# A change to a kernel

A Trainium2 kernel in raw Bass. Each change is traced through the code before it is run; then its result is given, and at the end why.

## The kernel

This version passes the check below. Parts that the changes do not touch are left out, as marked.

~~~python
import concourse.bass as bass
from concourse import mybir
from contextlib import ExitStack
NB = 2
C = 128
H = W = 16
N = H * W
NT = N // 128
CQ = C // 8
HEADS, D = 8, 16
QUAD = 32
HG = C // QUAD
NG = HEADS // HG
EMB = 64
HID = 2 * C
TAPS = 9
# ... lines 17 to 19 left out
EPS_GN, EPS_LN = 1e-6, 1e-5
# ... lines 21 to 32 left out
    for name, width in pack:
# ... lines 34 to 36 left out
def build(nc, x, pack_a, pack_b, pack_c, taps, out):
# ... lines 38 to 41 left out
    with ExitStack() as ctx:
        def sb(name, shape):
            return ctx.enter_context(nc.sbuf_tensor(name, shape, fp32))
# ... lines 45 to 52 left out
        def A(name):
            return wa[:, at_a[name][0]:at_a[name][1]]
        def B(name):
            return wb[:, at_b[name][0]:at_b[name][1]]
        def K(name):
            return wc[:, at_c[name][0]:at_c[name][1]]
        ident = A("ident")
        tapw = sb("tapw", [128, TAPS * C])
        convw = sb("convw", [128, TAPS, C])
        wg = sb("wg", [128, 3 * C])
        wpvT = sb("wpvT", [128, C])
        bias0 = sb("bias0", [128, 1])
# ... lines 65 to 70 stand in the diff
        w2g = sb("w2g", [128, 2, C])
        warm = sb16("warm", [128, 512])
        gelu_first = sb("gelu_first", [128, 1])
        mhalf = sb("mhalf", [128, 4])
        def per_batch(name, shape):
            return [sb(f"{name}_{b}", shape) for b in range(NB)]
        x0 = per_batch("x0", [128, N])
        st0 = per_batch("st0", [128, 6])
        mv0 = sb("mv0", [128, NB, 2])
        gs0 = sb("gs0", [128, NB, 2])
        nm0, ve0, rstd0, a0, nb0 = (sb(name, [128, NB]) for name in ("nm0", "ve0", "rstd0", "a0", "nb0"))
# ... lines 82 to 111 left out
        p2 = [sb(f"p2_{i}", [128, NT, N]) for i in range(P2_RING)]
        pT2 = [sb(f"pT2_{i}", [128, NT, N]) for i in range(PT2_RING)]
        rb2, o2 = per_batch("rb2", [128, N]), per_batch("o2", [128, N])
# ... lines 115 to 121 stand in the diff
        vprod = [p2[n // NT][:, n % NT, :].rearrange("p (h w) -> p h w", h=H) for n in range(TAPS - 1)]
        kacc = per_batch("kacc", [128, 2, H, W])
        kc = per_batch("kc", [128, N])
        nmk, sumk, rsk = per_batch("nmk", [128, 1]), per_batch("sumk", [128, 1]), per_batch("rsk", [128, 2])
        ek, ekT = per_batch("ek", [128, N]), per_batch("ekT", [128, NT, C])
        v3 = per_batch("v3", [128, NT, C])
        mq, sq, rq = (per_batch(n, [128, NT, HEADS]) for n in ("mq", "sq", "rq"))
# ... lines 129 to 137 stand in the diff
        LA, LB, LC, LD = (bank[6], bank[4]), (bank[3], bank[7]), (bank[2], bank[0]), (bank[5], bank[1])
        STEPS = NB * HEADS
        def head_of(u):
# ... lines 141 to 143 left out
        CENTRE_FIRST = [(0, 0), (0, -1)] + [(dy, dx) for dy in (-1, 0, 1) for dx in (-1, 0, 1) if (dy, dx) not in ((0, 0), (0, -1))]
        def tap(name, dy, dx):
            return K(name)[:, 3 * (dy + 1) + dx + 1:3 * (dy + 1) + dx + 2]
# ... lines 147 to 149 left out
        NAMES = """a2_in warm_set vec a_in x0_in x1_in b_in c_in tap_in zeroed mhalf_set wg_done conv_w wpv_p wpv_w bias0_w gbv_w outw_c w1g_w w1c_w
            w2g_w w1m_p w2m_p w2c_w gin0_d g0_p ve0_d rstd0_d hn0_d q0_p k0_p v0_p q0_d k0_d v0_d s0_p max0_d e0_d
            rs0_d t0_p pT0_d rb0_p rb0_d pv0_p x1_d qk1_p v1_p q1_d k1_d v1_d s1_p max1_d e1_d rs1_d t1_p
# ... lines 153 to 160 stand in the diff
        @block.sync
        def _(sp):
            sp.dma_start(x0[0][:, :], x[0].rearrange("c h w -> c (h w)")).then_inc(s["x0_in"], 16)
# ... lines 164 to 169 left out
            for part in range(PARTS):
                for n, places in enumerate((slice(PARTS * part, min(PARTS * (part + 1), PAIRS)), slice(part, PAIRS, PARTS))):
                    if part < PARTS - 1:
                        sp.wait_ge(s["part_d"], 2 * part + n + 1)
                    else:
                        sp.wait_ge(s["parts_d"], n + 1)
                    rows = stacks_dram[n].rearrange("h d j n -> (h d) j n")[:, places, :]
                    copies = len(range(PAIRS)[places])
                    sp.dma_start(rows, parts2[n][:, part:part + 1, :].broadcast_to([128, copies, N])).then_inc(s["spilled"], 16)
            sp.wait_ge(s["spilled"], 16 * 2 * PARTS)
# ... lines 180 to 182 left out
            for b in range(NB):
                sp.wait_ge(s["y_d"], b + 1)
                sp.dma_start(out[b].rearrange("c h w -> c (h w)"), y[b][:, :]).then_inc(s["stored"], 16)
            sp.wait_ge(s["stored"], 16 * NB)
        @block.gpsimd
        def _(pool):
            nc.gpsimd.memset(mhalf[:, :], -0.5).then_inc(s["mhalf_set"], 1)
            for b in range(NB):
                for dx in range(3):
                    nc.gpsimd.memset(fsh[dx][b][:, :, :], 0.0).then_inc(s["zeroed"], 1)
# ... lines 193 to 201 stand in the diff
            pool.wait_ge(s["c_in"], 16)
            nc.gpsimd.tensor_scalar(w1g[:, :], K("w1T"), A("ff_g1"), 1.0, ALU.mult, ALU.mult).then_inc(s["w1g_w"], 1)
            for j in range(2):
                nc.gpsimd.tensor_scalar(w2g[:, j, :], tiles(K("w2T"))[:, j, :], A("ff_g2")[:, j:j + 1], 1.0,
                                        ALU.mult, ALU.mult).then_inc(s["w2g_w"], 1)
            nc.gpsimd.tensor_scalar(wg[:, :], K("w1x1T"), A("norm_g"), 1.0, ALU.mult, ALU.mult).then_inc(s["wg_done"], 1)
            pool.wait_ge(s["wg_done"], 1)
            pool.wait_ge(s["tap_in"], 16)
            for t in range(TAPS):
                nc.gpsimd.tensor_tensor(convw[:, t, :], wg[:, C:2 * C], tapw[:, t * C:(t + 1) * C], ALU.mult).then_inc(s["conv_w"], 1)
            for u in range(HEADS):
                b, h = head_of(u)
                pool.wait_ge(s["q2_d"], 1)
                nc.gpsimd.tensor_scalar(qh2[:, h, :], q2[b][:, :], B("headcol")[:, h:h + 1], 1.0,
                                        ALU.mult, ALU.mult).then_inc(s["qh2_d"], 1)
# ... lines 217 to 223 stand in the diff
                def stage(b):
                    for n in range(first, last):
                        (oy, ox), (iy, ix) = shifted(*CENTRE_FIRST[n])
                        pool.wait_ge(s["vprod_d"], TAPS * b + n + 1)
                        if n > 1:
                            pool.wait_ge(s["vsum_d"], (TAPS - 1) * b + n - 1)
                        nc.gpsimd.tensor_add(vacc[b][:, oy, ox], vacc[b][:, oy, ox], vprod[n - 1][:, iy, ix]).then_inc(s["vsum_d"], 1)
                return stage
            def rs2_widen(b):
                pool.wait_ge(s["rs2_d"], b + 1)
                nc.gpsimd.tensor_copy(rsx2[b][:, :, :, :], rsum2[b][:, :, :].unsqueeze(3).broadcast_to([128, NT, HEADS, D])).then_inc(s["rsx2_d"], 1)
# ... lines 235 to 238 left out
        def _(act):
# ... lines 240 to 245 left out
            def k0_evac(b):
                act.wait_ge(s["k0_p"], b + 1)
                nc.scalar.activation(k0[b][:, :], bank[4 * b + 1][:, 0:N], ACT.Identity, bias=A("bk0")).then_inc(s["k0_d"], 1)
            def v0_evac(b):
                act.wait_ge(s["v0_p"], b + 1)
                nc.scalar.activation(v0[b][:, :, :], tiles(bank[4 * b + 2], 4)[:, 0:NT, :], ACT.Copy).then_inc(s["v0_d"], 1)
            def exps0(b):
                exps(b, bank[4 * b + 3], p0, nmax[b][:, 0:NT], psums[b][:, 0:NT], s["max0_d"], s["e0_d"])
            def p0T_evac(b):
                act.wait_ge(s["t0_p"], b + 1)
                nc.scalar.activation(pT0[b][:, :, :], tiles(bank[4 * b]), ACT.Copy).then_inc(s["pT0b_d"], 1)
            def rb0_evac(b):
                act.wait_ge(s["rb0_p"], b + 1)
                nc.scalar.activation(rb0[b][:, :], bank[4 * b + 1][:, 0:N], ACT.Copy).then_inc(s["rb0_d"], 1)
            def k1_evac(b):
                act.wait_ge(s["qk1_p"], b + 1)
                nc.scalar.activation(k1[b][:, :], bank[4 * b][QUAD:2 * QUAD, 0:N], ACT.Identity, bias=A("bk1")[0:QUAD, :]).then_inc(s["k1_d"], 1)
            def v1_evac(b):
                act.wait_ge(s["v1_p"], b + 1)
                nc.scalar.activation(v1[b][:, :, :], tiles(bank[4 * b + 3], 4)[:, 0:NT, :], ACT.Copy, scale=A("gpam")).then_inc(s["v1_d"], 1)
            def exps1(b):
                exps(b, bank[4 * b + 2], p1, nmax[b][:, NT:2 * NT], psums[b][:, NT:2 * NT], s["max1_d"], s["e1_d"])
            def p1T_evac(b):
                act.wait_ge(s["t1_p"], b + 1)
                nc.scalar.activation(pT1[b][:, :, :], tiles(bank[4 * b]), ACT.Copy).then_inc(s["pT1b_d"], 1)
            def rb1_evac(b):
                act.wait_ge(s["rb1_p"], b + 1)
                nc.scalar.activation(rb1[b][:, :], bank[4 * b + 1][:, 0:N], ACT.Copy).then_inc(s["rb1_d"], 1)
            def pamT_evac(b):
                act.wait_ge(s["pamT_p"], b + 1)
                nc.scalar.activation(pamT[b][:, :, :], tiles(bank[4 * b], 4)[:, 0:NT, :], ACT.Copy).then_inc(s["pamT_d"], 1)
            def energy_exp(b):
                act.wait_ge(s["min_d"], b + 1)
                nc.scalar.activation(ce[b][:, :], bank[4 * b + 1][:, 0:C], ACT.Exp, bias=cmin[b][:, :], scale=-1.0,
# ... lines 280 to 286 stand in the diff
                act.wait_ge(s["v2_zeroed"], b + 1)
                heads = tiles(bank[4 * b + 2], 4)[:, 0:NT, :].rearrange("p t (i e d) -> p t i e d", i=HG, e=NG)
                padded = v2[b][:, :, :].rearrange("p t (g i e d) -> p t g i e d", g=NG, i=HG, e=NG)
                for g in range(NG):
                    nc.scalar.activation(padded[:, :, g, :, g, :], heads[:, :, :, g, :], ACT.Copy).then_inc(s["v2_d"], 1)
# ... lines 292 to 299 left out
            def head_evac(u):
# ... lines 301 to 303 left out
                nc.scalar.activation(pT2[u % PT2_RING][:, :, :], tiles(bank[4 + u % T2_BANKS]), ACT.Copy).then_inc(s["pT2o_d"], 1)
            def rb2_evac(b):
                act.wait_ge(s["rb2_p"], b + 1)
                nc.scalar.activation(rb2[b][:, :], LA[b][:, 0:N], ACT.Copy).then_inc(s["rb2_d"], 1)
            def rs2_widen(b):
                act.wait_ge(s["rs2_d"], b + 1)
                nc.scalar.activation(rsx2[b][:, :, :, :], rsum2[b][:, :, :].unsqueeze(3).broadcast_to([128, NT, HEADS, D]),
                                     ACT.Copy).then_inc(s["rsx2_d"], 1)
            def shift_edges(b):
                act.wait_ge(s["f_d"], b + 1)
                act.wait_ge(s["zeroed"], 3 * NB)
                nc.scalar.activation(fsh[0][b][:, 1:H + 1, 1:W], fsh[1][b][:, 1:H + 1, 0:W - 1], ACT.Copy).then_inc(s["f0_d"], 1)
                nc.scalar.activation(fsh[2][b][:, 1:H + 1, 0:W - 1], fsh[1][b][:, 1:H + 1, 1:W], ACT.Copy).then_inc(s["f2_d"], 1)
            def v_products(first, last):
                def stage(b):
                    act.wait_ge(s["v1x1_p"], b + 1)
                    act.wait_ge(s["t2_p"], STEPS)
                    for n in range(first, last):
                        if b and n:
                            act.wait_ge(s["vsum_d"], n)
                        dst = vprod[n - 1] if n else vacc[b][:, :, :]
                        nc.scalar.activation(dst, LC[b][:, 0:N].rearrange("p (h w) -> p h w", h=H), ACT.Copy,
                                             scale=tap("vdw", *CENTRE_FIRST[n])).then_inc(s["vprod_d"], 1)
                return stage
# ... lines 328 to 330 left out
            def k_exp(b):
# ... lines 332 to 334 left out
            def ekT_evac(b):
                act.wait_ge(s["ekT_p"], b + 1)
                nc.scalar.activation(ekT[b][:, :, :], tiles(LB[b], 4)[:, 0:NT, :], ACT.Copy).then_inc(s["ekT_d"], 1)
            def v3_evac(b):
                act.wait_ge(s["v3_p"], b + 1)
                nc.scalar.activation(v3[b][:, :, :], tiles(LD[b], 4)[:, 0:NT, :], ACT.Copy).then_inc(s["v3_d"], 1)
            def qT_evac(b):
                act.wait_ge(s["qT_p"], b + 1)
                nc.scalar.activation(qT[b][:, :], LB[b][:, 0:N], ACT.Copy).then_inc(s["qT_d"], 1)
# ... lines 344 to 352 stand in the diff
            def gelu(b):
                act.wait_ge(s["rs5_d"], b + 1)
                act.wait_ge(s["h_p"], b + 1)
                for t in range(NT):
                    nc.scalar.activation(h3[b][:, t, :], tiles(LD[b])[:, t, :], ACT.Gelu,
                                         scale=rs3[b][:, 2, t:t + 1]).then_inc(s["h_d"], 1)
# ... lines 359 to 367 stand in the diff
                for n, src in enumerate((q2[1], k2[1])):
                    nc.scalar.activation(parts2[n][:, 0, :], src[:, :], ACT.Copy).then_inc(s["part_d"], 1)
            def second_parts(b):
# ... lines 371 to 377 stand in the diff
            for u in range(STEPS + LAG):
                if u >= LAG and (u - LAG) % 2:
                    head_evac(u - LAG)
                if u < STEPS:
                    head_exps(u)
                if u == 0:
# ... lines 384 to 395 stand in the diff
            counts = {}
            def vec_done(name):
                counts.setdefault(name, []).append(sum(len(c) for c in counts.values()) + 1)
            def vec_at(name, nth):
                return counts[name][nth - 1]
            def vec_last(name):
                return counts[name][-1]
            def norm_stats(b, n, src, ready, ve_d, count):
                for t in range(NT):
                    dve.wait_ge(ready, count(t))
                    nc.vector.bn_stats(st3[b][:, n, t, :], src(t)).then_inc(s["vec"], 1)
# ... lines 407 to 416 stand in the diff
            nc.vector.memset(warm[:, :], 0.0).then_inc(s["warm_set"], 1)
            for b in range(NB):
                dve.wait_ge(s[f"x{b}_in"], 16)
                nc.vector.bn_stats(st0[b][:, :], x0[b][:, :]).then_inc(s["vec"], 1)
                vec_done("st0")
            for b in range(NB):
                dve.wait_ge(s["vec"], vec_at("st0", b + 1))
                nc.vector.bn_aggr(mv0[:, b, :], st0[b][:, :]).then_inc(s["vec"], 1)
                vec_done("mv0")
            for b in range(NB):
                dve.wait_ge(s["vec"], vec_at("mv0", b + 1))
                nc.vector.scalar_tensor_tensor(mv0[:, b, 1:2], mv0[:, b, 0:1], mv0[:, b, 0:1], mv0[:, b, 1:2],
                                               ALU.mult, ALU.add).then_inc(s["gin0_d"], 1)
            dve.wait_ge(s["g0_p"], 1)
            nc.vector.tensor_copy(gs0[:, :, :].rearrange("p b m -> p (b m)"), bank[0][:, 0:2 * NB]).then_inc(s["vec"], 1)
            vec_done("g0")
            dve.wait_ge(s["vec"], vec_at("g0", 1))
            nc.vector.scalar_tensor_tensor(nm0[:, :], gs0[:, :, 0], -1.0, gs0[:, :, 0], ALU.mult, ALU.mult).then_inc(s["vec"], 1)
            vec_done("nm0")
            dve.wait_ge(s["vec"], vec_at("nm0", 1))
            nc.vector.scalar_tensor_tensor(ve0[:, :], gs0[:, :, 1], EPS_GN, nm0[:, :], ALU.add, ALU.add).then_inc(s["ve0_d"], 1)
            dve.wait_ge(s["rstd0_d"], 1)
            nc.vector.tensor_scalar_mul(a0[:, :], rstd0[:, :], A("gamma")).then_inc(s["vec"], 1)
            vec_done("a0")
            dve.wait_ge(s["vec"], vec_at("a0", 1))
            for b in range(NB):
                nc.vector.scalar_tensor_tensor(nb0[:, b:b + 1], a0[:, b:b + 1], gs0[:, b, 0:1], A("beta"),
                                               ALU.mult, ALU.subtract).then_inc(s["vec"], 1)
                vec_done("nb0")
            for b in range(NB):
                dve.wait_ge(s["vec"], vec_at("nb0", b + 1))
                nc.vector.tensor_scalar(hn0[b][:, :], x0[b][:, :], a0[:, b:b + 1], nb0[:, b:b + 1],
                                        ALU.mult, ALU.subtract).then_inc(s["hn0_d"], 1)
            dve.wait_ge(s["wpv_p"], 1)
            nc.vector.tensor_copy(wpvT[:, :], bank[3][:, 0:C]).then_inc(s["wpv_w"], 1)
            nc.vector.tensor_add(bias0[:, :], bank[3][:, C:C + 1], A("bp0")).then_inc(s["bias0_w"], 1)
            def q0_evac(b):
                dve.wait_ge(s["q0_p"], b + 1)
                nc.vector.tensor_scalar(q0[b][:, :], bank[4 * b][:, 0:N], A("bq0"), float(C) ** -0.5,
                                        ALU.add, ALU.mult).then_inc(s["q0_d"], 1)
            def xb0_sum(b):
                dve.wait_ge(s["bias0_w"], 1)
                nc.vector.tensor_scalar_add(xb0[b][:, :], x0[b][:, :], bias0[:, :]).then_inc(s["vec"], 1)
# ... lines 460 to 465 left out
            def p0T_evac(b):
                dve.wait_ge(s["t0_p"], b + 1)
                nc.vector.tensor_copy(pT0[b][:, :, :], tiles(bank[4 * b])).then_inc(s["pT0_d"], 1)
            def centre_ff_1(b):
                dve.wait_ge(s["w1m_p"], 1)
                nc.vector.tensor_sub(w1c[:, :], w1g[:, :], bank[6][:, 0:HID]).then_inc(s["w1c_w"], 1)
            def centre_ff_2(b):
                dve.wait_ge(s["w2m_p"], 1)
# ... lines 474 to 479 stand in the diff
                nc.vector.tensor_mul(t0[b][:, :], bank[4 * b + 2][:, 0:N], rb0[b][:, :]).then_inc(s["vec"], 1)
                vec_done("n0")
                dve.wait_ge(s["vec"], vec_at("n0", b + 1))
                dve.wait_ge(s["vec"], vec_at("xb0", b + 1))
                nc.vector.tensor_add(x1[b][:, :], t0[b][:, :], xb0[b][:, :]).then_inc(s["x1_d"], 1)
            def q1_evac(b):
                dve.wait_ge(s["qk1_p"], b + 1)
                nc.vector.tensor_scalar_add(q1[b][:, :], bank[4 * b][0:QUAD, 0:N], A("bq1")[0:QUAD, :]).then_inc(s["q1_d"], 1)
            def xb1_sum(b):
                if b == 0:
                    nc.vector.tensor_mul(gbv[:, :], A("gpam"), A("bv1")).then_inc(s["gbv_w"], 1)
                    dve.wait_ge(s["gbv_w"], 1)
                dve.wait_ge(s["x1_d"], b + 1)
                nc.vector.tensor_scalar_add(xb1[b][:, :], x1[b][:, :], gbv[:, :]).then_inc(s["vec"], 1)
# ... lines 494 to 499 left out
            def p1T_evac(b):
                dve.wait_ge(s["t1_p"], b + 1)
                nc.vector.tensor_copy(pT1[b][:, :, :], tiles(bank[4 * b])).then_inc(s["pT1_d"], 1)
            def embedding_evac(b):
                dve.wait_ge(s["emb_p"], 1)
                nc.vector.tensor_scalar(qe2[:, :], bank[5][:, 0:N], D ** -0.5, None, ALU.mult).then_inc(s["vec"], 1)
                vec_done("qe2")
                nc.vector.tensor_copy(ke2[:, :], bank[5][:, N:2 * N]).then_inc(s["emb_d"], 1)
            def pam_sum(b):
                dve.wait_ge(s["pv1_p"], b + 1)
                dve.wait_ge(s["rb1_d"], b + 1)
                nc.vector.tensor_mul(t1[b][:, :], bank[4 * b + 3][:, 0:N], rb1[b][:, :]).then_inc(s["vec"], 1)
                vec_done("n1")
                dve.wait_ge(s["vec"], vec_at("n1", b + 1))
# ... lines 514 to 523 left out
                nc.vector.tensor_scalar(outws[:, 1:2], outws[:, 0:1], -1.0 / C, None, ALU.mult).then_inc(s["vec"], 1)
                vec_done("outw_neg")
                dve.wait_ge(s["vec"], vec_at("outw_neg", 1))
                nc.vector.tensor_scalar_add(outwc[:, :], outwc[:, :], outws[:, 1:2]).then_inc(s["outw_c"], 1)
# ... lines 528 to 627 left out
            def q_max(b):
                dve.wait_ge(s["q3_p"], b + 1)
                q = tiles(LA[b], 4)[:, 0:NT, :].rearrange("p t (h d) -> p t h d", h=HEADS)
                nc.vector.tensor_reduce(mq[b][:, :, :], q, AX.X, ALU.max).then_inc(s["vec"], 1)
                vec_done("mq")
                dve.wait_ge(s["vec"], vec_at("mq", b + 1))
                nc.vector.tensor_tensor(qs[b][:, :, :, :], q, heads(mq, b), ALU.subtract).then_inc(s["qs_d"], 1)
            def q_norm(b):
# ... lines 636 to 638 left out
                dve.wait_ge(s["vec"], vec_at("sq", b + 1))
                nc.vector.reciprocal(rq[b][:, :, :], sq[b][:, :, :]).then_inc(s["vec"], 1)
                vec_done("rq")
                dve.wait_ge(s["vec"], vec_at("rq", b + 1))
                nc.vector.tensor_tensor(qn[b][:, :, :, :], eq[b][:, :, :, :], heads(rq, b), ALU.mult).then_inc(s["qn_d"], 1)
            def k_sums(b):
# ... lines 645 to 647 left out
                dve.wait_ge(s["vec"], vec_at("rkr", b + 1))
                nc.vector.tensor_scalar(rsk[b][:, 1:2], rsk[b][:, 0:1], D ** -0.5, None, ALU.mult).then_inc(s["vec"], 1)
                vec_done("rk")
            def context(b):
                dve.wait_ge(s["ctx_p"], b + 1)
                dve.wait_ge(s["vec"], vec_at("rk", b + 1))
                nc.vector.scalar_tensor_tensor(cm[b][:, :], LC[b][:, 0:C], rsk[b][:, 1:2], K("headmask"),
                                               ALU.mult, ALU.mult).then_inc(s["cm_d"], 1)
            def silu(b):
                dve.wait_ge(s["th_d"], b + 1)
                nc.vector.scalar_tensor_tensor(s3[b][:, :], th[b][:, :], 1.0, LA[b][:, 0:N],
                                               ALU.add, ALU.mult).then_inc(s["s3_d"], 1)
# ... lines 660 to 682 stand in the diff
                    nc.vector.tensor_sub(rest2[n][:, :], src[:, :], parts2[n][:, 0, :]).then_inc(s["rest_d"], 1)
            def third_parts(b):
                for n in range(2):
                    dve.wait_ge(s["part_d"], n + 3)
                    nc.vector.tensor_sub(parts2[n][:, 2, :], rest2[n][:, :], parts2[n][:, 1, :]).then_inc(s["parts_d"], 1)
            between = {8: head_sums, 12: o2_norm, 13: x3_sum, 14: x3_stats, 16: f_norm}
            for u in range(STEPS + LAG):
# ... lines 690 to 699 left out
                if u in between:
                    between[u](0)
            for stage, b in ((head_sums, 1), (k_taps_0, 0), (k_taps_3, 0), (o2_norm, 1), (k_taps_6, 0), (x3_sum, 1), (x3_stats, 1),
                             (k_taps_8, 0), (f_norm, 1), (q_max, 0), (k_sums, 0), (k_taps_0, 1), (q_norm, 0), (k_taps_3, 1),
# ... lines 704 to 710 stand in the diff
            def spread(dst, rows, width=128):
                return nc.tensor.transpose(dst, rows, ident)
            def transposes(dst, src, done, ready=None, count=0):
                for t in range(NT):
                    if ready is not None:
                        pe.wait_ge(ready, count + t + 1)
                    for i in range(NT):
                        last = nc.tensor.transpose(tiles(dst)[:, i, t * 128:(t + 1) * 128],
                                                   src[:, t, i * 128:(i + 1) * 128], ident)
                last.then_inc(done, 1)
            def keep_clock(n, dst):
# ... lines 722 to 732 left out
            nc.tensor.matmul(bank[3][:, C:C + 1], A("wpT0"), A("bv0"), start=True, stop=True).then_inc(s["wpv_p"], 1)
            keep_clock(2, bank[7])
            def q0_product(b):
                pe.wait_ge(s["hn0_d"], b + 1)
                nc.tensor.matmul(bank[4 * b][:, 0:N], A("wqT0"), hn0[b][:, :], start=True, stop=True).then_inc(s["q0_p"], 1)
            def k0_product(b):
                nc.tensor.matmul(bank[4 * b + 1][:, 0:N], A("wkT0"), hn0[b][:, :], start=True, stop=True).then_inc(s["k0_p"], 1)
# ... lines 740 to 745 left out
            def scores0(b):
# ... lines 747 to 749 left out
                for t in range(NT):
                    last = nc.tensor.matmul(tiles(bank[4 * b + 3])[:, t, :], q0[b][:, t * 128:(t + 1) * 128], k0[b][:, :],
                                            start=True, stop=True)
                last.then_inc(s["s0_p"], 1)
            def ff_mean_1(b):
# ... lines 755 to 757 left out
                nc.tensor.matmul(bank[6][:, 0:HID], K("cmean"), w1g[:, :], start=True, stop=True).then_inc(s["w1m_p"], 1)
            def ff_mean_2(b):
# ... lines 760 to 767 stand in the diff
                for t in range(NT):
                    last = spread(bank[4 * b + 1][:, t * 128:(t + 1) * 128], rs[b][:, t:t + 1].broadcast_to([128, 128]))
# ... lines 770 to 795 left out
            def embedding(b):
                for n, we in enumerate(("wqe", "wke")):
                    last = nc.tensor.matmul(bank[5][:, n * N:(n + 1) * N], B(we)[0:EMB, :], B("emb")[0:EMB, :], start=True, stop=True)
                last.then_inc(s["emb_p"], 1)
            def p1_transposes(b):
                transposes(bank[4 * b], p1[b], s["t1_p"], s["e1_d"], NT * b)
            def scale1(b):
                pe.wait_ge(s["rs1_d"], b + 1)
                if b == 1:
                    pe.wait_ge(s["emb_d"], 1)
# ... lines 806 to 812 left out
            def pam_transposes(b):
                pe.wait_ge(s["pam_d"], b + 1)
                for t in range(NT):
                    last = nc.tensor.transpose(bank[4 * b][:, t * C:(t + 1) * C], pam[b][:, t * 128:(t + 1) * 128], ident)
# ... lines 817 to 822 left out
                last.then_inc(s["cen_p"], 1)
            def ce_transpose(b):
                pe.wait_ge(s["ce_d"], b + 1)
                if b == 1:
                    pe.wait_ge(s["w2c_w"], 2)
                nc.tensor.transpose(bank[4 * b + 2][:, 0:C], ce[b][:, :], ident).then_inc(s["ceT_p"], 1)
            def co_product(b):
                pe.wait_ge(s["ceT_d"], b + 1)
                nc.tensor.matmul(bank[4 * b + 3][:, 0:N], ceT[b][:, :], pam[b][:, :], start=True, stop=True).then_inc(s["co_p"], 1)
            def qk2(b):
                pe.wait_ge(s["x2_d"], b + 1)
# ... lines 834 to 839 stand in the diff
                last.then_inc(s["v2_p"], 1)
            for stage, b in ((q0_product, 0), (k0_product, 0), (q0_product, 1), (k0_product, 1), (scores0, 0), (scores0, 1),
                             (v0_product, 0), (v0_product, 1), (p0_transposes, 0), (scale0, 0), (p0_transposes, 1), (scale0, 1), (mix0, 0),
                             (mix0, 1),
                             (qk1_product, 0), (v1_product, 0), (qk1_product, 1), (scores1, 0), (scores1, 1), (v1_product, 1),
                             (embedding, 0),
# ... lines 846 to 852 stand in the diff
                if u < S2_BANKS:
                    pe.wait_ge((s["q2_d"], s["k2_d"], s["v2_d"])[u], (1, 1, NG)[u])
# ... lines 855 to 890 left out
            def keep_before_rb6(b):
# ... lines 892 to 894 left out
            def column_spread(dst, rows, done):
                for t in range(NT):
                    last = spread(dst[:, t * 128:(t + 1) * 128], rows(t))
                last.then_inc(done, 1)
            def rb2_spread(b):
                pe.wait_ge(s["rsx2_d"], b + 1)
                pe.wait_ge(s["v2_d"], NG * NB)
                column_spread(LA[b], lambda t: rsx2[b][:, t, :, :].rearrange("p h d -> p (h d)"), s["rb2_p"])
            def w2_out(b):
                pe.wait_ge(s["o2_d"], b + 1)
                nc.tensor.matmul(LA[b][:, 0:N], B("wout"), o2[b][:, :], start=True, stop=True).then_inc(s["w2_p"], 1)
            def x3_transposes(b):
                pe.wait_ge(s["x3_d"], b + 1)
                for t in range(NT):
                    last = nc.tensor.transpose(LA[b][:, t * C:(t + 1) * C], x3[b][:, t * 128:(t + 1) * 128], ident)
                last.then_inc(s["x3T_p"], 1)
# ... lines 911 to 916 stand in the diff
                nc.tensor.matmul(LB[b][:, 0:N], wg[:, 0:C], fsh[1][b][:, 1:H + 1, :].rearrange("p h w -> p (h w)"),
                                 start=True, stop=True).then_inc(s["k1x1_p"], 1)
            def conv(j, first, last):
                def stage(b):
                    pe.wait_ge(s["conv_w"], TAPS)
                    for n, (dx, dy) in enumerate((dx, dy) for dx in (1, 0, 2) for dy in range(3)):
                        if not first <= n < last:
                            continue
                        if dx == 0:
                            pe.wait_ge(s["f0_d"], b + 1)
                        if dx == 2:
                            pe.wait_ge(s["f2_d"], b + 1)
                        row = dy + j * (H // NT)
                        product = nc.tensor.matmul(LA[b][:, j * C:(j + 1) * C],
                                                   fsh[dx][b][:, row:row + H // NT, :].rearrange("p h w -> p (h w)"),
                                                   convw[:, 3 * dy + dx, :], start=(n == 0), stop=(n == TAPS - 1))
                    if j == NT - 1 and last == TAPS:
                        product.then_inc(s["q3_p"], 1)
# ... lines 935 to 939 left out
            def v_transposes(b):
                pe.wait_ge(s["vsum_d"], (TAPS - 1) * (b + 1))
# ... lines 942 to 951 left out
            def ctx_product(b):
# ... lines 953 to 956 left out
                last.then_inc(s["ctx_p"], 1)
            def q_transposes(b):
                pe.wait_ge(s["qn_d"], b + 1)
                pe.wait_ge(s["ekT_d"], b + 1)
                for t in range(NT):
                    last = nc.tensor.transpose(LB[b][:, t * 128:(t + 1) * 128],
                                               qn[b][:, t, :, :].rearrange("p h d -> p (h d)"), ident)
                last.then_inc(s["qT_p"], 1)
            def o3_product(b):
                pe.wait_ge(s["cm_d"], b + 1)
                pe.wait_ge(s["qT_d"], b + 1)
                nc.tensor.matmul(LA[b][:, 0:N], cm[b][:, :], qT[b][:, :], start=True, stop=True).then_inc(s["o3_p"], 1)
            def y_products(b):
                pe.wait_ge(s["outw_c"], 1)
                pe.wait_ge(s["s3_d"], b + 1)
                for t in range(NT):
# ... lines 973 to 1001 stand in the diff
                if u < STEPS:
                    head_scores(u)
                if u == 0:
                    v2_product(1)
# ... lines 1006 to 1011 left out
                if u in between:
                    between[u](0)
            for stage, b in ((k_1x1, 0), (v_1x1, 0), (last_mix, 1), (rb2_spread, 1), (conv(0, 0, 5), 0), (w2_out, 1),
                             (conv(0, 5, 8), 0), (x3_transposes, 1), (conv(0, 8, TAPS), 0), (conv(1, 0, 7), 0),
                             (rb3_spread, 1), (conv(1, 7, TAPS), 0), (v_1x1, 1), (k_1x1, 1), (conv(0, 0, TAPS), 1),
                             (ek_transposes, 0), (conv(1, 0, TAPS), 1), (v_transposes, 0), (q_transposes, 0),
# ... lines 1018 to 1026 stand in the diff
    f = np.float32
    nf = nt = EMB // 4
    ln_x = np.concatenate([np.array([-2.0], f), np.log2(np.arange(1, H * nf, dtype=f))])
# ... lines 1030 to 1035 left out
    freq = np.broadcast_to(freq[:, :, None], (2 * nf, H, W))
    time = np.broadcast_to(time[:, None, :], (2 * nt, H, W))
    return np.concatenate([freq, time], axis=0).reshape(EMB, N)
def _layout(inputs):
# ... lines 1040 to 1065 left out
    def pack(names):
        at, width = places(names)
# ... lines 1068 to 1089 left out
~~~

## The check

Each version is built for the chip and then run in the instruction-level simulator with its race detector on. The run must end, and the outputs must be finite and agree with the reference within bounds. A version can fail by a data race, a semaphore race, a deadlock, NaN or inf, wrong values, a read of memory that it has not written, or a refusal by the build. The simulator fills memory that was never written with NaN and refuses most reads of bytes that still belong to an earlier tile. The race detector takes semaphore waits and drains, with what follows from them, as order. Queue order serves between TensorE's matmuls and transposes, except in the row-tile case below; on another engine it does not order a compute instruction's write after an earlier compute instruction's read, whatever the distance. It also counts as data races, when nothing orders them, two engines on one PSUM bank and 32-partition quadrant, reads included; two matmuls from different row tiles of one tiling mode into one bank and quadrant; and two Pool instructions in which different Q7 cores both read or both write the same 16 partitions, the cores being counted from each operand's start partition. A wait on an engine's compute instruction covers its earlier compute instructions. Most reads of SBUF or PSUM bytes last written under another tensor's name are refused, padding included.

## Change 1, to the kernel above

~~~diff
--- before.py
+++ after.py
@@ -65,6 +65,7 @@
         gbv = sb("gbv", [128, 1])
         outwc = sb("outwc", [128, C])
         outws = sb("outws", [128, 2])
+        outwgT, outwg = sb("outwgT", [128, C]), sb("outwg", [128, C])
         w1c = sb("w1c", [128, HID])
         w1g = sb("w1g", [128, HID])
         w2c = sb("w2c", [128, 2, C])
@@ -115,7 +116,6 @@
         x3, xc3 = per_batch("x3", [128, N]), per_batch("xc3", [128, N])
         st3 = per_batch("st3", [128, 4, NT, 6])
         mv3 = per_batch("mv3", [128, 4, NT, 2])
-        ve3 = per_batch("ve3", [128, 4, NT])
         rs3 = per_batch("rs3", [128, 4, NT])
         fsh = [per_batch(f"fsh{dx}", [128, H + 2, W]) for dx in range(3)]
         vacc = per_batch("vacc", [128, H, W])
@@ -129,9 +129,10 @@
         qs, eq, qn = (per_batch(n, [128, NT, HEADS, D]) for n in ("qs", "eq", "qn"))
         qT, cm = per_batch("qT", [128, N]), per_batch("cm", [128, C])
         th, s3 = per_batch("th", [128, N]), per_batch("s3", [128, N])
-        ycg, x4a, x4 = per_batch("ycg", [128, N]), per_batch("x4a", [128, N]), per_batch("x4", [128, N])
+        x3T, x4T, yT = (per_batch(n, [128, NT, C]) for n in ("x3T", "x4T", "yT"))
+        x4 = per_batch("x4", [128, N])
         h3, hT3 = per_batch("h3", [128, NT, HID]), per_batch("hT3", [128, 2, N])
-        rb4, fo, y = per_batch("rb4", [128, N]), per_batch("fo", [128, N]), per_batch("y", [128, N])
+        y = per_batch("y", [128, N])
         bank = [ctx.enter_context(nc.psum_tensor(f"bank{i}", [128, 512], fp32)) for i in range(8)]
         def tiles(t, n=NT):
             return t[:, :].rearrange("p (t c) -> p t c", t=n)
@@ -153,8 +154,8 @@
             pT1_d pT0b_d pT1b_d rb1_p rb1_d pv1_p pam_d pamT_p pamT_d cen_p min_d ce_d ceT_p ceT_d co_p x2_d q2_p k2_p v2_p
             q2_d k2_d v2_d s2_p e2_d t2_p pT2e_d pT2o_d pv2_p rs2_d qh2_d rsx2_d f0_d f2_d rb2_p rb2_d o2_d w2_p
             x3_d x3T_p ve3_d rs3_d mean3_p xc3_d rb3_p f_d k3m_d ek_d ekT_p ekT_d v3_d qs_d eq_d qn_d qT_p qT_d
-            ctx_p cm_d o3_p th_d s3_d yc_p yT_p ycg_d ve4_d rs4_d rb4_p x4_d x4T_p ve5_d rs5_d h_p h_d ve6_d
-            rs6_d rb6_p rb6_d hT_p hT_d ff_p y_d emb_p emb_d v2_zeroed table_set stored part_d rest_d parts_d spilled
+            ctx_p cm_d o3_p th_d s3_d yg_p yT_p x3T_d ve4_d rs4_d x4_d x4T_d x4t_p ve5_d rs5_d h_p h_d ve6_d
+            rs6_d hT_p hT_d ff_p yT_d yt_p y_d outwgT_w outwg_p outwg_w emb_p emb_d v2_zeroed table_set stored part_d rest_d parts_d spilled
             stacks0_in stacks1_in max2_d k1x1_p v1x1_p vprod_d vsum_d v3_p q3_p""".split()
         s = {n: sem(n) for n in NAMES}
         block = ctx.enter_context(nc.Block())
@@ -193,9 +194,6 @@
             for b in range(NB):
                 nc.gpsimd.memset(v2[b][:, :, :], 0.0).then_inc(s["v2_zeroed"], 1)
             pool.wait_ge(s["mhalf_set"], 1)
-            def inverse_root(dst, src, ready, done, b, width):
-                pool.wait_ge(ready, b + 1)
-                nc.gpsimd.tensor_tensor(dst, src, mhalf[:, 0:width], ALU.pow).then_inc(done, 1)
             pool.wait_ge(s["ve0_d"], 1)
             nc.gpsimd.tensor_tensor(rstd0[:, :], ve0[:, :], mhalf[:, 0:NB], ALU.pow).then_inc(s["rstd0_d"], 1)
             pool.wait_ge(s["a_in"], 16)
@@ -217,7 +215,10 @@
             for b in range(NB):
                 nc.gpsimd.memset(kacc[b][:, 1, :, :], 0.0).then_inc(s["zeroed"], 1)
             def root(n, ready, done):
-                return lambda b: inverse_root(rs3[b][:, n, :], ve3[b][:, n, :], ready, done, b, NT)
+                def stage(b):
+                    pool.wait_ge(ready, NT * (b + 1))
+                    nc.gpsimd.scalar_tensor_tensor(rs3[b][:, n, :], mv3[b][:, n, :, 1], EPS_LN, mhalf[:, 0:NT], ALU.add, ALU.pow).then_inc(done, 1)
+                return stage
             root3, root4 = root(0, s["ve3_d"], s["rs3_d"]), root(1, s["ve4_d"], s["rs4_d"])
             root5, root6 = root(2, s["ve5_d"], s["rs5_d"]), root(3, s["ve6_d"], s["rs6_d"])
             def v_sums(first, last):
@@ -280,7 +281,7 @@
                                      accum_out=csum[b][:, :]).then_inc(s["ce_d"], 1)
             for stage, b in ((k0_evac, 0), (k0_evac, 1), (exps0, 0), (exps0, 1), (v0_evac, 0), (rb0_evac, 0), (v0_evac, 1), (p0T_evac, 1),
                              (rb0_evac, 1), (k1_evac, 0), (v1_evac, 0), (k1_evac, 1), (exps1, 0), (exps1, 1), (v1_evac, 1), (rb1_evac, 0),
-                             (p1T_evac, 1), (rb1_evac, 1), (pamT_evac, 0), (pamT_evac, 1), (energy_exp, 0), (energy_exp, 1)):
+                             (p1T_evac, 1), (rb1_evac, 1), (pamT_evac, 0), (pamT_evac, 1), (energy_exp, 0), (energy_exp, 1), (outwg_evac, 0)):
                 stage(b)
             def v2_evac(b):
                 act.wait_ge(s["v2_p"], b + 1)
@@ -344,9 +345,15 @@
             def o3_tanh(b):
                 act.wait_ge(s["o3_p"], b + 1)
                 nc.scalar.activation(th[b][:, :], LA[b][:, 0:N], ACT.Tanh, scale=0.5).then_inc(s["th_d"], 1)
-            def yc_evac(b):
-                act.wait_ge(s["yc_p"], b + 1)
-                nc.scalar.activation(ycg[b][:, :], LC[b][:, 0:N], ACT.Copy, scale=A("out_norm_g")).then_inc(s["ycg_d"], 1)
+            def outwg_evac(b):
+                act.wait_ge(s["outwg_p"], 1)
+                nc.scalar.activation(outwg[:, :], bank[6][:, 0:C], ACT.Copy).then_inc(s["outwg_w"], 1)
+            def x3T_evac(b):
+                act.wait_ge(s["ve3_d"], NT * (b + 1))
+                nc.scalar.activation(x3T[b][:, :, :], tiles(LA[b], 4)[:, 0:NT, :], ACT.Copy).then_inc(s["x3T_d"], 1)
+            def x4_evac(b):
+                act.wait_ge(s["x4t_p"], b + 1)
+                nc.scalar.activation(x4[b][:, :], LA[b][:, 0:N], ACT.Copy).then_inc(s["x4_d"], 1)
             def gelu_table(b):
                 act.wait_ge(s["mhalf_set"], 1)
                 nc.scalar.activation(gelu_first[:, :], mhalf[:, 0:1], ACT.Gelu).then_inc(s["table_set"], 1)
@@ -359,9 +366,9 @@
             def hT_evac(b):
                 act.wait_ge(s["hT_p"], b + 1)
                 nc.scalar.activation(hT3[b][:, :, :], tiles(LC[b]), ACT.Copy).then_inc(s["hT_d"], 1)
-            def rb6_evac(b):
-                act.wait_ge(s["rb6_p"], b + 1)
-                nc.scalar.activation(rb4[b][:, :], LB[b][:, 0:N], ACT.Copy).then_inc(s["rb6_d"], 1)
+            def y_evac(b):
+                act.wait_ge(s["yt_p"], b + 1)
+                nc.scalar.activation(y[b][:, :], LB[b][:, 0:N], ACT.Copy).then_inc(s["y_d"], 1)
             def first_parts(b):
                 act.wait_ge(s["q2_d"], NB)
                 act.wait_ge(s["k2_d"], NB)
@@ -371,7 +378,7 @@
                 for n in range(2):
                     act.wait_ge(s["rest_d"], n + 1)
                     nc.scalar.activation(parts2[n][:, 1, :], rest2[n][:, :], ACT.Copy).then_inc(s["part_d"], 1)
-            between = {11: rb2_evac, 17: shift_edges}
+            between = {11: rb2_evac, 15: x3T_evac, 17: shift_edges}
             v2_evac(0)
             first_parts(1)
             second_parts(1)
@@ -384,12 +391,12 @@
                     v2_evac(1)
                 if u in between:
                     between[u](0)
-            for stage, b in ((rs2_widen, 1), (v_products(0, 4), 0), (rb2_evac, 1), (v_products(4, TAPS), 0), (k_exp, 0),
+            for stage, b in ((rs2_widen, 1), (v_products(0, 4), 0), (rb2_evac, 1), (v_products(4, TAPS), 0), (x3T_evac, 1), (k_exp, 0),
                              (shift_edges, 1), (v_products(0, 2), 1), (q_exp, 0), (v_products(2, TAPS), 1), (ekT_evac, 0),
                              (qT_evac, 0), (v3_evac, 0),
                              (k_exp, 1), (q_exp, 1), (ekT_evac, 1), (v3_evac, 1), (qT_evac, 1), (o3_tanh, 0),
-                             (o3_tanh, 1), (gelu_table, 1), (yc_evac, 0), (yc_evac, 1), (gelu, 0), (gelu, 1), (hT_evac, 0),
-                             (hT_evac, 1), (rb6_evac, 0), (rb6_evac, 1)):
+                             (o3_tanh, 1), (gelu_table, 1), (x4_evac, 0), (x4_evac, 1), (gelu, 0), (gelu, 1), (hT_evac, 0),
+                             (hT_evac, 1), (y_evac, 0), (y_evac, 1)):
                 stage(b)
         @block.vector
         def _(dve):
@@ -407,10 +414,7 @@
                     vec_done("st")
                 dve.wait_ge(s["vec"], vec_last("st"))
                 for t in range(NT):
-                    nc.vector.bn_aggr(mv3[b][:, n, t, :], st3[b][:, n, t, :]).then_inc(s["vec"], 1)
-                    vec_done("mv")
-                dve.wait_ge(s["vec"], vec_last("mv"))
-                nc.vector.tensor_scalar_add(ve3[b][:, n, :], mv3[b][:, n, :, 1], EPS_LN).then_inc(ve_d, 1)
+                    nc.vector.bn_aggr(mv3[b][:, n, t, :], st3[b][:, n, t, :]).then_inc(ve_d, 1)
             def row_max(b, scores, ready, nm, max_d):
                 dve.wait_ge(ready, b + 1)
                 nc.vector.tensor_reduce(nm, tiles(scores), AX.X, ALU.max, negate=True).then_inc(max_d, 1)
@@ -474,6 +478,7 @@
                 for j in range(2):
                     nc.vector.scalar_tensor_tensor(w2c[:, j, :], bank[6][:, HID:HID + C], -0.5, w2g[:, j, :],
                                                    ALU.mult, ALU.add).then_inc(s["w2c_w"], 1)
+                nc.vector.tensor_scalar(outwgT[:, :], bank[6][:, HID + C:HID + 2 * C], A("out_norm_g"), None, ALU.mult).then_inc(s["outwgT_w"], 1)
             def x1_sum(b):
                 dve.wait_ge(s["pv0_p"], b + 1)
                 dve.wait_ge(s["rb0_d"], b + 1)
@@ -660,23 +665,22 @@
             def y_stats(b):
                 norm_stats(b, 1, lambda t: tiles(LD[b], 4)[:, t, :], s["yT_p"], s["ve4_d"], lambda t: b + 1)
             def x4_sum(b):
-                dve.wait_ge(s["rb4_p"], b + 1)
-                dve.wait_ge(s["ycg_d"], b + 1)
-                nc.vector.tensor_mul(x4a[b][:, :], LB[b][:, 0:N], ycg[b][:, :]).then_inc(s["vec"], 1)
-                vec_done("x4a")
-                dve.wait_ge(s["vec"], vec_at("x4a", b + 1))
-                nc.vector.tensor_add(x4[b][:, :], x4a[b][:, :], x3[b][:, :]).then_inc(s["x4_d"], 1)
+                dve.wait_ge(s["rs4_d"], b + 1)
+                dve.wait_ge(s["yg_p"], b + 1)
+                dve.wait_ge(s["x3T_d"], b + 1)
+                for t in range(NT):
+                    nc.vector.scalar_tensor_tensor(x4T[b][:, t, :], tiles(LC[b], 4)[:, t, :], rs3[b][:, 1, t:t + 1], x3T[b][:, t, :],
+                                                   ALU.mult, ALU.add).then_inc(s["x4T_d"], 1)
             def x4_stats(b):
-                norm_stats(b, 2, lambda t: tiles(LA[b], 4)[:, t, :], s["x4T_p"], s["ve5_d"], lambda t: b + 1)
+                norm_stats(b, 2, lambda t: x4T[b][:, t, :], s["x4T_d"], s["ve5_d"], lambda t: NT * b + t + 1)
             def h_stats(b):
                 norm_stats(b, 3, lambda t: h3[b][:, t, :], s["h_d"], s["ve6_d"], lambda t: NT * b + t + 1)
             def y_sum(b):
                 dve.wait_ge(s["ff_p"], b + 1)
-                dve.wait_ge(s["rb6_d"], b + 1)
-                nc.vector.tensor_mul(fo[b][:, :], LA[b][:, 0:N], rb4[b][:, :]).then_inc(s["vec"], 1)
-                vec_done("fo")
-                dve.wait_ge(s["vec"], vec_at("fo", b + 1))
-                nc.vector.tensor_add(y[b][:, :], fo[b][:, :], x4[b][:, :]).then_inc(s["y_d"], 1)
+                dve.wait_ge(s["rs6_d"], b + 1)
+                for t in range(NT):
+                    nc.vector.scalar_tensor_tensor(yT[b][:, t, :], tiles(LA[b], 4)[:, t, :], rs3[b][:, 3, t:t + 1], x4T[b][:, t, :],
+                                                   ALU.mult, ALU.add).then_inc(s["yT_d"], 1)
             def rests(b):
                 for n, src in enumerate((q2[1], k2[1])):
                     dve.wait_ge(s["part_d"], n + 1)
@@ -704,7 +708,7 @@
                              (k_taps_6, 1), (k_taps_8, 1),
                              (q_max, 1), (context, 0), (k_sums, 1), (q_norm, 1), (context, 1), (silu, 0), (silu, 1),
                              (y_stats, 0), (y_stats, 1),
-                             (x4_sum, 0), (x4_sum, 1), (x4_stats, 0), (x4_stats, 1), (h_stats, 0), (h_stats, 1), (y_sum, 0), (y_sum, 1)):
+                             (x4_sum, 0), (x4_stats, 0), (x4_sum, 1), (x4_stats, 1), (h_stats, 0), (h_stats, 1), (y_sum, 0), (y_sum, 1)):
                 stage(b)
         @block.tensor
         def _(pe):
@@ -760,8 +764,13 @@
                 pe.wait_ge(s["w2g_w"], 2)
                 pe.wait_ge(s["w1c_w"], 1)
                 for j in range(2):
-                    last = nc.tensor.matmul(bank[6][:, HID:HID + C], K("cmean"), w2g[:, j, :], start=(j == 0), stop=(j == 1))
-                last.then_inc(s["w2m_p"], 1)
+                    nc.tensor.matmul(bank[6][:, HID:HID + C], K("cmean"), w2g[:, j, :], start=(j == 0), stop=(j == 1))
+                pe.wait_ge(s["outw_c"], 1)
+                nc.tensor.transpose(bank[6][:, HID + C:HID + 2 * C], outwc[:, :], ident).then_inc(s["w2m_p"], 1)
+            def outwg_transpose(b):
+                pe.wait_ge(s["w2c_w"], 2)
+                pe.wait_ge(s["outwgT_w"], 1)
+                nc.tensor.transpose(bank[6][:, 0:C], outwgT[:, :], ident).then_inc(s["outwg_p"], 1)
             def p0_transposes(b):
                 transposes(bank[4 * b], p0[b], s["t0_p"], s["e0_d"], NT * b)
             def row_scale(b, rs, rb_p):
@@ -834,6 +843,7 @@
                 for n, (wx, done) in enumerate((("wqx", s["q2_p"]), ("wkx", s["k2_p"]))):
                     nc.tensor.matmul(bank[4 * b + n][:, 0:N], B(wx), x2[b][:, :], start=True, stop=True).then_inc(done, 1)
             def v2_product(b):
+                pe.wait_ge(s["outwg_w"], 1)
                 for t in range(NT):
                     last = nc.tensor.matmul(bank[4 * b + 2][:, t * C:(t + 1) * C], x2[b][:, t * 128:(t + 1) * 128], B("wv2"),
                                             start=True, stop=True)
@@ -846,7 +856,7 @@
                              (p1_transposes, 0), (scale1, 0), (p1_transposes, 1), (mix1, 0), (scale1, 1), (mix1, 1),
                              (pam_transposes, 0), (ff_mean_1, 0), (energy, 0), (pam_transposes, 1), (ff_mean_2, 0), (energy, 1),
                              (ce_transpose, 0), (co_product, 0),
-                             (ce_transpose, 1), (co_product, 1), (qk2, 0), (v2_product, 0), (qk2, 1)):
+                             (ce_transpose, 1), (outwg_transpose, 0), (co_product, 1), (qk2, 0), (v2_product, 0), (qk2, 1)):
                 stage(b)
             def head_scores(u):
                 b, h = head_of(u)
@@ -911,6 +921,7 @@
                 nc.tensor.matmul(LB[b][:, 0:N], K("cmean"), x3[b][:, :], start=True, stop=True).then_inc(s["mean3_p"], 1)
             def rb3_spread(b):
                 pe.wait_ge(s["rs3_d"], b + 1)
+                pe.wait_ge(s["x3T_d"], b + 1)
                 column_spread(LA[b], lambda t: rs3[b][:, 0, t:t + 1].broadcast_to([128, 128]), s["rb3_p"])
             def k_1x1(b):
                 pe.wait_ge(s["f_d"], b + 1)
@@ -973,29 +984,36 @@
                     last = nc.tensor.matmul(LD[b][:, t * C:(t + 1) * C], s3[b][:, t * 128:(t + 1) * 128], outwc[:, :],
                                             start=True, stop=True)
                 last.then_inc(s["yT_p"], 1)
-                nc.tensor.matmul(LC[b][:, 0:N], outwc[:, :], s3[b][:, :], start=True, stop=True).then_inc(s["yc_p"], 1)
-            def rb4_spread(b):
-                pe.wait_ge(s["rs4_d"], b + 1)
-                column_spread(LB[b], lambda t: rs3[b][:, 1, t:t + 1].broadcast_to([128, 128]), s["rb4_p"])
+                pe.wait_ge(s["outwg_w"], 1)
+                for t in range(NT):
+                    last = nc.tensor.matmul(LC[b][:, t * C:(t + 1) * C], s3[b][:, t * 128:(t + 1) * 128], outwg[:, :],
+                                            start=True, stop=True)
+                last.then_inc(s["yg_p"], 1)
+            def x4_transposes(b):
+                for t in range(NT):
+                    pe.wait_ge(s["x4T_d"], NT * b + t + 1)
+                    last = nc.tensor.transpose(LA[b][:, t * 128:(t + 1) * 128], x4T[b][:, t, :], ident)
+                last.then_inc(s["x4t_p"], 1)
             def h_products(b):
                 pe.wait_ge(s["x4_d"], b + 1)
                 pe.wait_ge(s["w1c_w"], 1)
-                for t in range(NT):
-                    last = nc.tensor.transpose(LA[b][:, t * C:(t + 1) * C], x4[b][:, t * 128:(t + 1) * 128], ident)
-                last.then_inc(s["x4T_p"], 1)
                 for t in range(NT):
                     last = nc.tensor.matmul(tiles(LD[b])[:, t, :], x4[b][:, t * 128:(t + 1) * 128], w1c[:, :], start=True, stop=True)
                 last.then_inc(s["h_p"], 1)
             def h_transposes(b):
                 transposes(LC[b], h3[b], s["hT_p"], s["h_d"], NT * b)
-            def ff_product_0(b):
+            def ff_product(b):
                 pe.wait_ge(s["hT_d"], b + 1)
-                nc.tensor.matmul(LA[b][:, 0:N], w2c[:, 0, :], hT3[b][:, 0, :], start=True, stop=False)
-            def ff_product_1(b):
-                nc.tensor.matmul(LA[b][:, 0:N], w2c[:, 1, :], hT3[b][:, 1, :], start=False, stop=True).then_inc(s["ff_p"], 1)
-            def rb6_spread(b):
-                pe.wait_ge(s["rs6_d"], b + 1)
-                column_spread(LB[b], lambda t: rs3[b][:, 3, t:t + 1].broadcast_to([128, 128]), s["rb6_p"])
+                for t in range(NT):
+                    for j in range(2):
+                        last = nc.tensor.matmul(LA[b][:, t * C:(t + 1) * C], hT3[b][:, j, t * 128:(t + 1) * 128], w2c[:, j, :],
+                                                start=(j == 0), stop=(j == 1))
+                last.then_inc(s["ff_p"], 1)
+            def y_transposes(b):
+                for t in range(NT):
+                    pe.wait_ge(s["yT_d"], NT * b + t + 1)
+                    last = nc.tensor.transpose(LB[b][:, t * 128:(t + 1) * 128], yT[b][:, t, :], ident)
+                last.then_inc(s["yt_p"], 1)
             keep_in_heads = {10: 2, 11: 3}
             between = {11: rb2_spread, 13: w2_out, 14: x3_transposes, 16: rb3_spread}
             for u in range(STEPS + LAG):
@@ -1018,9 +1036,9 @@
                              (keep_before_v, 1), (ctx_product, 0), (ek_transposes, 1), (keep_before_v, 1), (v_transposes, 1),
                              (ctx_product, 1), (q_transposes, 1), (o3_product, 0),
                              (o3_product, 1), (y_products, 0), (y_products, 1), (keep_before_rb4, 1),
-                             (rb4_spread, 0), (rb4_spread, 1), (h_products, 0), (h_products, 1), (keep_before_rb6, 1),
+                             (x4_transposes, 0), (x4_transposes, 1), (h_products, 0), (h_products, 1), (keep_before_rb6, 1),
                              (h_transposes, 0), (h_transposes, 1),
-                             (ff_product_0, 0), (rb6_spread, 0), (ff_product_1, 0), (ff_product_0, 1), (rb6_spread, 1), (ff_product_1, 1)):
+                             (ff_product, 0), (ff_product, 1), (y_transposes, 0), (y_transposes, 1)):
                 stage(b)
 def _embedding():
     import numpy as np
~~~

### Trace

1. Hunks in order.
- SBUF: `outwgT`, `outwg` `[128, C]` added; `ve3`, `ycg`, `x4a`, `rb4`, `fo` dropped; `x3T`, `x4T`, `yT` `[128, NT, C]` added.
- `NAMES`: adds `yg_p x3T_d x4T_d x4t_p yT_d yt_p outwgT_w outwg_p outwg_w`; drops `yc_p ycg_d rb4_p x4T_p rb6_p rb6_d`.
- Pool: `inverse_root` dropped; `root` does add and pow in one instruction on `mv3`, after `NT * (b + 1)`.
- ACT: `outwg_evac` (bank 6), `x3T_evac` (LA), `x4_evac` (LA), `y_evac` (LB) added; `yc_evac` and `rb6_evac` gone.
- DVE: `norm_stats` ends at `bn_aggr`, raising `ve_d`; `centre_ff_2` also writes `outwgT` from bank 6 columns 384:512; `x4_sum`, `x4_stats`, `y_sum` work on transposed rows.
- PE: `ff_mean_2` adds a transpose into bank 6 columns 384:512; `outwg_transpose` writes bank 6 columns 0:128; `v2_product` and `rb3_spread` gain waits; the tail uses `x4_transposes`, `ff_product`, `y_transposes`.

2. `norm_stats` and `root`. For b=0 the two `bn_aggr` raise `ve_d` to 1 and 2, and Pool waits for 2; for b=1 it waits for 4. The `bn_aggr` pair follows `dve.wait_ge(s["vec"], vec_last("st"))`, so `st3` is complete. The dropped "mv" entries go with their dropped increments of `vec`, so the printed count stays consistent. The new Pool operands are `mv3[...,1]` and `mhalf[:, 0:NT]`, each `[128, 2]` in SBUF, with `mhalf_set` awaited earlier on Pool. No PSUM operand reaches Pool.

3. `x3T_evac` reads LA[b] after `ve3_d >= 2(b+1)`. Does it meet the DVE statistics reads on that bank? The `bn_aggr` increments come after the wait on the `bn_stats` instructions, so those reads are over. `rb3_spread` then waits for `x3T_d` b+1 before overwriting LA[b]. The evacuation and its overwrite are both closed. ACT reaches it at u=15 for b=0. PE's wait is in `rb3_spread` at u=16 for b=0, and ACT's need there is only the statistics of step 14; no cycle appears in printed lines.

4. The layout of bank 6, 512 fp32 columns. `ff_mean_1` writes 0:256 and `ff_mean_2` writes 256:384; the new transpose writes 384:512. `HID + 2 * C` is 256 + 256 = 512, so the bank is exactly filled. DVE reads them in `centre_ff_1` and `centre_ff_2`; `ff_mean_2` waits for `w1c_w`, so the first read is over before it writes. The transposed operand `outwc` comes from DVE under `outw_c`, which is awaited. The increment of `w2m_p` sits on the last PE instruction; as the Trainium skill's TensorE page states, matmuls complete in program order, so it covers the two mean products as well.

5. Could the new wait on `outw_c` deadlock? DVE's order of the stage that computes `outwc` is in omitted lines. A cycle needs DVE to wait, before that stage, for something PE issues after that wait in `ff_mean_2`; the printed lines do not show this.

6. Who else uses bank 6 near these stages? `bank[4 * b + 2]` with b=1 is bank 6. The changed PE list reads `(ce_transpose, 1), (outwg_transpose, 0), (co_product, 1)`. `ce_transpose(1)` is `nc.tensor.transpose(bank[4 * b + 2][:, 0:C], ce[b][:, :], ident).then_inc(s["ceT_p"], 1)`, so it puts the transposed attention of batch 1 in bank 6, columns 0:128. For b=0 the target is bank 2, no overlap.

7. The next PE instruction is `nc.tensor.transpose(bank[6][:, 0:C], outwgT[:, :], ident)`: the same columns 0:128, all four quadrants. What holds it until `ceT` of batch 1 has been taken out? Its waits are `w2c_w` at 2 and `outwgT_w` at 1. `w2c_w >= 2` was already met before `ce_transpose(1)`, which waits for it when b is 1. `ceT_d` at 2 is only awaited afterwards, in `co_product(1)`.

8. Could `outwgT_w` cover the evacuation? It is raised in `centre_ff_2`, directly after the two `w2c_w` instructions, with no wait between. The evacuation of `ceT[1]` must follow `ceT_p` = 2, which needs `w2c_w` = 2. If it is on DVE, it must follow `centre_ff_2` in queue order, or DVE would stall before raising `w2c_w`; so `outwgT_w` is raised before it. If it is on ACT, `outwgT_w` cannot order it either. The omitted body of that evacuation does not matter: `co_product` takes `ceT[b]` from SBUF, the transpose leaves it only in bank 6, and no wait of `outwg_transpose` names a later event.

9. The run by hand: PE issues `ce_transpose(1)`, raises `ceT_p` to 2, finds both waits of `outwg_transpose` met or nearly met, and overwrites columns 0:128. Another engine, released by `ceT_p` = 2, reads those columns in the meantime. The two accesses share bytes, bank 6 and quadrants, and nothing orders them. The Trainium skill's PSUM page says the hardware neither arbitrates nor stalls a TensorE write against an engine read of one bank and quadrant. If the transpose wins, `ceT[1]` also holds gain weights in place of attention.

10. A second exposure follows. ACT's `outwg_evac` reads bank 6 after `outwg_p`, also with no wait for `ceT_d`. If DVE evacuates `ceT[1]`, two readers may meet in the bank. A third: `ce_transpose(1)` waits for `w2c_w` but not `outwgT_w`, so its write may meet the DVE read of columns 384:512, unless an omitted DVE order through `min_d` and `ce_d` covers it. That one stays undecided.

11. Later uses of bank 6. `v2_product` waits for `outwg_w`, closing the ACT read of `outwg_evac` before `v2_product(1)` writes bank 6.

12. The tail, briefly. `x4_sum` writes `x4T` tile t from LC[b], after `yg_p`, with `rs4_d` and `x3T_d`; `x4T_d` reaches 2 then 4, matching `NT * b + t + 1` in `x4_stats` and `x4_transposes`. PSUM provides only one tensor input there. `ff_product` closes each tile's two-matmul group before opening the next, so a `start` clears no open sum. It overwrites LA[b] after `hT_d`, which descends from `h_p`, `x4_d` and thus `x4_evac`. `y_transposes` fills LB[b] per `yT_d`, and `y_evac` waits for `yt_p`. These chains hold.

13. Weighing: step 7 is an unordered write over a pending read in bank 6 and holds on every schedule, as the detector judges by waits. The possible collisions of step 10 are of the same kind. The deadlock of step 5 is unsupported by printed lines, and wrong values would come behind the report. The forecast is a data race on bank 6 between `outwg_transpose` and the evacuation of `ceT[1]`.

Verdict before the run: it fails with a data race (chance of passing: 4 in 100).

### Result

The version was refused by the build.

~~~text
ValueError: I-132: Engine Pool is invalid for TensorScalarPtr instruction. Must be DVE. A scalar_tensor_tensor runs only on the Vector engine (DVE), and the compiler refuses the program. Use nc.vector.scalar_tensor_tensor
  line 1106, in kernel: build(nc, *args)
  line 188, in build: @block.gpsimd
  line 238, in _: stage(b)
  line 220, in stage: nc.gpsimd.scalar_tensor_tensor(rs3[b][:, n, :], mv3[b][:, n, :, 1], EPS_LN, mhalf[:, 0:NT], ALU.add, ALU.pow).then_inc(done, 1)
~~~

## Trying a fix

The message refuses `nc.gpsimd.scalar_tensor_tensor` in `root` (line 220): that form runs only on DVE. The change wrote it to fold `EPS_LN` and `ALU.pow` into one instruction. Here Pool can add and then raise to the power in forms it accepts, with a wait between them; leaving both on Pool still relieves DVE. `ve3` and further counts of `mhalf_set` supply that. Three further faults are mended. ACT's stage list names `outwg_evac` before its `def`, so Python has no value for it. Steps 7 to 9 found `outwg_transpose` overwriting bank 6 before `ceT[1]` leaves; placed after `co_product(1)` it inherits `ceT_d >= 2`. `ce_transpose(1)` also lacks a wait for the `outwgT` read of that bank, so `outwgT_w` is awaited there.

~~~diff
--- before.py
+++ after.py
@@ -117,4 +117,5 @@
         st3 = per_batch("st3", [128, 4, NT, 6])
         mv3 = per_batch("mv3", [128, 4, NT, 2])
+        ve3 = per_batch("ve3", [128, 4, NT])
         rs3 = per_batch("rs3", [128, 4, NT])
         fsh = [per_batch(f"fsh{dx}", [128, H + 2, W]) for dx in range(3)]
@@ -215,8 +216,12 @@
             for b in range(NB):
                 nc.gpsimd.memset(kacc[b][:, 1, :, :], 0.0).then_inc(s["zeroed"], 1)
+            eps_done = []
             def root(n, ready, done):
                 def stage(b):
                     pool.wait_ge(ready, NT * (b + 1))
-                    nc.gpsimd.scalar_tensor_tensor(rs3[b][:, n, :], mv3[b][:, n, :, 1], EPS_LN, mhalf[:, 0:NT], ALU.add, ALU.pow).then_inc(done, 1)
+                    nc.gpsimd.tensor_scalar(ve3[b][:, n, :], mv3[b][:, n, :, 1], EPS_LN, 1.0, ALU.add, ALU.mult).then_inc(s["mhalf_set"], 1)
+                    eps_done.append(b)
+                    pool.wait_ge(s["mhalf_set"], 1 + len(eps_done))
+                    nc.gpsimd.tensor_tensor(rs3[b][:, n, :], ve3[b][:, n, :], mhalf[:, 0:NT], ALU.pow).then_inc(done, 1)
                 return stage
             root3, root4 = root(0, s["ve3_d"], s["rs3_d"]), root(1, s["ve4_d"], s["rs4_d"])
@@ -280,4 +285,7 @@
                 nc.scalar.activation(ce[b][:, :], bank[4 * b + 1][:, 0:C], ACT.Exp, bias=cmin[b][:, :], scale=-1.0,
                                      accum_out=csum[b][:, :]).then_inc(s["ce_d"], 1)
+            def outwg_evac(b):
+                act.wait_ge(s["outwg_p"], 1)
+                nc.scalar.activation(outwg[:, :], bank[6][:, 0:C], ACT.Copy).then_inc(s["outwg_w"], 1)
             for stage, b in ((k0_evac, 0), (k0_evac, 1), (exps0, 0), (exps0, 1), (v0_evac, 0), (rb0_evac, 0), (v0_evac, 1), (p0T_evac, 1),
                              (rb0_evac, 1), (k1_evac, 0), (v1_evac, 0), (k1_evac, 1), (exps1, 0), (exps1, 1), (v1_evac, 1), (rb1_evac, 0),
@@ -346,7 +354,4 @@
                 act.wait_ge(s["o3_p"], b + 1)
                 nc.scalar.activation(th[b][:, :], LA[b][:, 0:N], ACT.Tanh, scale=0.5).then_inc(s["th_d"], 1)
-            def outwg_evac(b):
-                act.wait_ge(s["outwg_p"], 1)
-                nc.scalar.activation(outwg[:, :], bank[6][:, 0:C], ACT.Copy).then_inc(s["outwg_w"], 1)
             def x3T_evac(b):
                 act.wait_ge(s["ve3_d"], NT * (b + 1))
@@ -835,4 +840,5 @@
                 if b == 1:
                     pe.wait_ge(s["w2c_w"], 2)
+                    pe.wait_ge(s["outwgT_w"], 1)
                 nc.tensor.transpose(bank[4 * b + 2][:, 0:C], ce[b][:, :], ident).then_inc(s["ceT_p"], 1)
             def co_product(b):
@@ -857,5 +863,5 @@
                              (pam_transposes, 0), (ff_mean_1, 0), (energy, 0), (pam_transposes, 1), (ff_mean_2, 0), (energy, 1),
                              (ce_transpose, 0), (co_product, 0),
-                             (ce_transpose, 1), (outwg_transpose, 0), (co_product, 1), (qk2, 0), (v2_product, 0), (qk2, 1)):
+                             (ce_transpose, 1), (co_product, 1), (outwg_transpose, 0), (qk2, 0), (v2_product, 0), (qk2, 1)):
                 stage(b)
             def head_scores(u):
~~~

Pool now uses two plain forms, and no semaphore is added: every further count of `mhalf_set` follows Pool's own wait for its first, so ACT's wait for 1 stays sound. ACT can resolve `outwg_evac`, and bank 6 passes from `ceT[1]` to the gain transpose through `ceT_d`. The main remaining risk is the left-out DVE order: `ff_mean_2` waits for `outw_c`, which could deadlock if that stage comes late. Left-out clock-keeping stages might also write a bank the new tail reads. Chance of passing: 66 in 100.

The patched version passed the check.

The pass confirms that the build accepts the split on Pool and that the checked order has no deadlock from `outw_c`, a risk the forecast rested on left-out lines; the patched version was not run on a chip. It cures the fault and keeps the epsilon add off DVE. It gives up the single Pool instruction and the early place of `outwg_transpose`. No run tested the new `outwgT_w` wait, the moved definition or the moved transpose alone.

## Why change 1 failed

The rule that decides the case is the build's own: it admits a `scalar_tensor_tensor` on one engine only, and the message alone gives it. Before the change, for these roots, DVE did the epsilon add and Pool did only a `tensor_tensor` with `ALU.pow`. Operands, counts and waits play no part in the refusal.

Two more rules stand behind it, neither reported by a run. A Python local must be bound before a list names it. A TensorE write must be ordered after another engine's pending read of the same PSUM bank and quadrant.

On a chip. The build refuses this version, so no program exists and nothing reaches a chip.

The trace in hindsight. Step 2 quoted the new Pool operands, found them in SBUF and correctly awaited, and closed with "No PSUM operand reaches Pool." It assumed that Pool accepts the operation. The printed kernel calls `scalar_tensor_tensor` only as `nc.vector`, and Pool's own power was a plain `tensor_tensor`; that contrast should have raised the engine question, though only the message states the rule.

No step visited the order of definitions. The ACT loop names `(outwg_evac, 0)` before the function is defined in the same block, which Python would refuse once that block was built; the Pool block is built first, so its message came first.

The bank 6 race of steps 6 to 9 and 13 stands on the printed waits, but no run reported it. The patched version orders that pair. Its wait for `outwgT_w` in `ce_transpose(1)` also closes step 10's third exposure, which the left-out lines may already have covered. Step 5 rightly declined to predict a deadlock. Step 13's forecast of a data race left out the build, which comes before any run.

To carry over. When a change fuses two instructions into one on another engine, check that the fused instruction itself is allowed there, as well as its operands' memories, and that each stage function is defined before the list that calls it.
